# A change to a kernel

A Trainium2 kernel in raw Bass. Each change is traced through the code before it is run; then its result is given, and at the end why.

## The inputs

From the reference program:

~~~python
kernel_name = 'mk_adj_resnorm_d1_adj_r2_a3c173'
_drawn_inputs = setup_inputs
def setup_inputs(seed: int=0):
    np.random.seed(seed)
    _w = jnp.asarray
    def _rec_inputs():
        import jax
        import jax.numpy as jnp
        _gk = jax.random.key(seed)
        x = -0.006082 + 1.001 * jax.random.normal(jax.random.fold_in(_gk, 1), (128, 128, 64), jnp.float32)
        _a = jax.random.bernoulli(jax.random.fold_in(_gk, 2), 0.125, (128, 128, 128))
        _a = jnp.logical_or(_a, jnp.swapaxes(_a, -1, -2))
        _a = jnp.logical_or(_a, jnp.eye(128, dtype=bool))
        _af = _a.astype(jnp.float32)
        _af = _af * jax.random.uniform(jax.random.fold_in(_gk, 3), (128, 128, 128), jnp.float32, 0.05, 4.42607)
        adj = _af
        return (x, adj)
    x, adj = _rec_inputs()
    def _L0_gnn_setup():
        import jax, jax.numpy as jnp
        import numpy as np
        key = jax.random.key(seed)
        ks = jax.random.split(key, 6)
        B, N, F, H, O = (2, 256, 64, 192, 64)
        x = jax.random.normal(ks[0], (B, N, F), dtype=jnp.float32)
        adj = jax.random.normal(ks[1], (B, N, N), dtype=jnp.float32)
        W1 = jax.random.normal(ks[2], (2 * F, H), dtype=jnp.float32) * (1.0 / np.sqrt(2 * F))
        b1 = jax.random.normal(ks[3], (H,), dtype=jnp.float32) * 0.02
        W2 = jax.random.normal(ks[4], (H, O), dtype=jnp.float32) * (1.0 / np.sqrt(H))
        b2 = jax.random.normal(ks[5], (O,), dtype=jnp.float32) * 0.02
        return {'x': x, 'adj': adj, 'W1': W1, 'b1': b1, 'W2': W2, 'b2': b2}
    _L0_gnn_all = _L0_gnn_setup()
    _L0_gnn_in = {k: v for k, v in _L0_gnn_all.items() if k in ('W1', 'b1', 'W2', 'b2')}
    del _L0_gnn_all
    return {'x': x, 'adj': adj, 'L0_gnn_W1': _L0_gnn_in['W1'], 'L0_gnn_b1': _L0_gnn_in['b1'], 'L0_gnn_W2': _L0_gnn_in['W2'], 'L0_gnn_b2': _L0_gnn_in['b2']}
def setup_inputs(seed=0):
    import zlib
    import numpy as np
    out = dict(_drawn_inputs(seed))
    spreads = {}
    factors = {'L0_gnn_b1': 3.864}
    for name, (base, spread) in spreads.items():
        noise = np.random.default_rng([zlib.crc32(name.encode()), seed]).standard_normal(out[name].shape)
        drawn = base * np.exp(spread * noise) if base else spread * noise
        out[name] = jnp.asarray(drawn.astype(out[name].dtype))
    for name, factor in factors.items():
        out[name] = (out[name] * factor).astype(out[name].dtype)
    return out
~~~

## The kernel

This version passes the check below.

~~~python
from contextlib import ExitStack
import concourse.bass as bass
from concourse import mybir
F32 = mybir.dt.float32
F32R = mybir.dt.float32r
BF16 = mybir.dt.bfloat16
I32 = mybir.dt.int32
ALU = mybir.AluOpType
ACT = mybir.ActivationFunctionType
AX = mybir.AxisListType
def wait(engine, semaphore, count):
    if not isinstance(count, int) or count > 0:
        engine.wait_ge(semaphore, count)
def gnn_layer(nc, x, adj, W1, b1, W2, b2, out):
    B, N, F = x.shape
    H = W1.shape[1]
    O = W2.shape[1]
    P = 128
    assert N == P and W1.shape[0] == 2 * F and O == F and B % 2 == 0 and P < H <= P + F
    H2 = H - P
    PER_BANK = 2
    BANKS = 3
    CS = PER_BANK * BANKS
    C = 8
    SLOTS = C * CS
    OC = -(-(N - SLOTS) // CS)
    EPS = 1e-5
    with ExitStack() as ctx:
        def sb(name, shape, dt):
            return ctx.enter_context(nc.sbuf_tensor(name, shape, dt))
        def psum(name, shape, dt):
            return ctx.enter_context(nc.psum_tensor(name, shape, dt))
        def sem(name):
            return ctx.enter_context(nc.semaphore(name))
        ident = sb("ident", [P, P], F32)
        ident_r = sb("ident_r", [P, P], F32R)
        below = sb("below", [P, P], F32)
        below_r = sb("below_r", [P, P], F32R)
        slot_no = sb("slot_no", [P, SLOTS, P], BF16)
        w1a = sb("w1a", [F, H], F32)
        w1b = sb("w1b", [F, H], F32)
        w_uv = sb("w_uv", [F + 1, 2 * H], F32)
        w2_top = sb("w2_top", [P, O], F32)
        w2_low = sb("w2_low", [H2 + 1, O], F32)
        eps = sb("eps", [P, 1], F32)
        adj_in = sb("adj_in", [P, 2, N], F32)
        x_in = sb("x_in", [P, 2, F], F32)
        x_res = sb("x_res", [P, 2, F], F32)
        mask_t = sb("mask_t", [P, N], F32R)
        slot = sb("slot", [P, 2, N], BF16)
        max_deg = sb("max_deg", [1, 2], I32)
        x_t = sb("x_t", [F + 1, N], F32)
        uv = sb("uv", [P, 2 * H], F32)
        uv_r = [sb(f"uv_r{q}", [P, 2, 2 * H + 2], F32R) for q in range(2)]
        relu_u = sb("relu_u", [P, H], F32)
        abs_u = sb("abs_u", [P, 2, H], F32)
        pick_b = sb("pick_b", [P, C, CS * N], BF16)
        pick = [sb(f"pick{q}", [P, C, CS * N], F32R) for q in range(2)]
        part = sb("part", [P, C, H], F32)
        linear0 = sb("linear0", [P, H], F32)
        linear = sb("linear", [P, H], F32)
        acc = [sb(f"acc{q}", [P, H + 1], F32) for q in range(2)]
        over = sb("over", [P, H], F32)
        h_t = sb("h_t", [P, 2 * N], F32)
        z = sb("z", [P, F], F32)
        scrap0 = sb("scrap0", [P, F], F32)
        scrap1 = sb("scrap1", [P, F], F32)
        neg_mean = sb("neg_mean", [P, 1], F32)
        sq_sum = sb("sq_sum", [P, 1], F32)
        std = sb("std", [P, 1], F32)
        rstd = sb("rstd", [P, 1], F32)
        shift = sb("shift", [P, 1], F32)
        y = sb("y", [P, 2, F], F32)
        D = [psum(f"D{i}", [P, BANKS, 512], F32) for i in range(2)]
        pa = psum("pa", [P, 512], F32)
        pv = psum("pv", [P, 512], F32)
        s_w = sem("s_w")
        pool_const = sem("pool_const")
        const = sem("const")
        adj_in_s = [sem("adj_in_s0"), sem("adj_in_s1")]
        x_in_s = [sem("x_in_s0"), sem("x_in_s1")]
        x_res_s = [sem("x_res_s0"), sem("x_res_s1")]
        out_s = [sem("out_s0"), sem("out_s1")]
        adj_t_ready = sem("adj_t_ready")
        x_t_ready = sem("x_t_ready")
        rank_ready = sem("rank_ready")
        uv_ready = sem("uv_ready")
        mv_ready = sem("mv_ready")
        h_t_ready = sem("h_t_ready")
        y_ready = sem("y_ready")
        D_ready = sem("D_ready")
        mask_done = sem("mask_done")
        slot_done = sem("slot_done")
        picked = sem("picked")
        part_done = sem("part_done")
        deg_done = sem("deg_done")
        linear0_done = sem("linear0_done")
        linear_done = sem("linear_done")
        z_done = sem("z_done")
        rstd_done = sem("rstd_done")
        x_t_done = sem("x_t_done")
        uv_done = sem("uv_done")
        high_done = sem("high_done")
        abs_done = sem("abs_done")
        pick_done = sem("pick_done")
        h_t_done = sem("h_t_done")
        mean_done = sem("mean_done")
        sq_done = sem("sq_done")
        std_done = sem("std_done")
        shift_done = sem("shift_done")
        norm_done = sem("norm_done")
        low_done = sem("low_done")
        acc_done = sem("acc_done")
        o_pick = sem("o_pick")
        o_D = sem("o_D")
        o_step = sem("o_step")
        o_acc = sem("o_acc")
        def in_pairs(engine, graph, last=1):
            graph(0, 0)
            graph(1, 1)
            with engine.Fori(1, B // 2 - last) as i:
                graph(2 * i, 0)
                graph(2 * i + 1, 1)
            for b in range(B - 2 * last, B):
                graph(b, b % 2)
        def landed(b, q):
            return 8 * (b - q) + 16
        block = ctx.enter_context(nc.Block())
        @block.sync
        def _(sp):
            sp.dma_start(w1a[:], W1[0:F]).then_inc(s_w, 16)
            sp.dma_start(w1b[:], W1[F:2 * F]).then_inc(s_w, 16)
            sp.dma_start(w_uv[F:F + 1, 0:H], b1.rearrange("(a h) -> a h", a=1)).then_inc(s_w, 16)
            sp.dma_start(w2_top[:], W2[0:P]).then_inc(s_w, 16)
            sp.dma_start(w2_low[0:H2], W2[P:H]).then_inc(s_w, 16)
            sp.dma_start(w2_low[H2:H2 + 1], b2.rearrange("(a o) -> a o", a=1)).then_inc(s_w, 16)
            def load(b, q):
                wait(sp, adj_t_ready, b - 1)
                sp.dma_start(adj_in[:, q], adj[b]).then_inc(adj_in_s[q], 16)
                wait(sp, x_t_ready, b - 1)
                sp.dma_start(x_in[:, q], x[b]).then_inc(x_in_s[q], 16)
            def load_residual(b, q):
                wait(sp, z_done, b - 1)
                sp.dma_start(x_res[:, q], x[b]).then_inc(x_res_s[q], 16)
            def store(b, q):
                sp.wait_ge(norm_done, b + 1)
                sp.dma_start(out[b], y[:, q]).then_inc(out_s[q], 16)
            load(0, 0)
            load(1, 1)
            load_residual(0, 0)
            load(2, 0)
            def graph(b, q):
                if not isinstance(b, int) or b + 3 < B:
                    load(b + 3, 1 - q)
                if not isinstance(b, int) or b + 1 < B:
                    load_residual(b + 1, 1 - q)
                if not isinstance(b, int) or b > 0:
                    store(b - 1, 1 - q)
            in_pairs(sp, graph, last=2)
            store(B - 1, 1)
            for q in range(2):
                sp.wait_ge(out_s[q], 8 * B)
        @block.gpsimd
        def _(pool):
            nc.gpsimd.memset(ident[:], 0.0).then_inc(pool_const, 1)
            nc.gpsimd.memset(below[:], 1.0).then_inc(pool_const, 1)
            nc.gpsimd.memset(eps[:], EPS).then_inc(pool_const, 1)
            for q in range(2):
                nc.gpsimd.memset(uv_r[q][:, :, 2 * H:2 * H + 2].bitcast(F32), 0.0).then_inc(pool_const, 1)
            pool.wait_ge(pool_const, 5)
            for q in range(2):
                nc.gpsimd.memset(uv_r[q][:, 0, 2 * H:2 * H + 1].bitcast(F32), 1.0).then_inc(pool_const, 1)
            nc.gpsimd.affine_select(out=ident[:], in_=ident[:], compare_op=ALU.not_equal, fill=1.0, base=0,
                                    pattern=[[-1, P]], channel_multiplier=1).then_inc(pool_const, 1)
            nc.gpsimd.affine_select(out=below[:], in_=below[:], compare_op=ALU.is_ge, fill=0.0, base=0,
                                    pattern=[[-1, P]], channel_multiplier=1).then_inc(pool_const, 1)
            nc.gpsimd.iota(slot_no[:], [[1, SLOTS], [0, P]], base=1, channel_multiplier=0,
                           allow_small_or_imprecise_dtypes=True).then_inc(pool_const, 1)
            def low(b, q):
                pool.wait_ge(high_done, b + 1)
                nc.gpsimd.tensor_tensor(uv_r[q][:, 1, 0:2 * H], uv[:], uv_r[q][:, 0, 0:2 * H].bitcast(F32),
                                        ALU.subtract).then_inc(low_done, 1)
            def add_part(b, q, c):
                pool.wait_ge(part_done, C * b + c + 1)
                if c == 0:
                    pool.wait_ge(linear_done, b + 1)
                    wait(pool, h_t_ready, b - 1)
                    so_far = linear[:]
                else:
                    pool.wait_ge(acc_done, C * b + c)
                    so_far = acc[q][:, 0:H]
                nc.gpsimd.tensor_tensor(acc[q][:, 0:H], so_far, part[:, c], ALU.add).then_inc(acc_done, 1)
            low(0, 0)
            def graph(b, q):
                add_part(b, q, 0)
                add_part(b, q, 1)
                if not isinstance(b, int) or b + 1 < B:
                    low(b + 1, 1 - q)
                for c in range(2, C):
                    add_part(b, q, c)
            in_pairs(pool, graph)
        @block.scalar
        def _(act):
            def copy_x_t(b):
                act.wait_ge(x_t_ready, b + 1)
                wait(act, uv_ready, b)
                nc.scalar.activation(x_t[0:F, :], pa[0:F, 0:N], ACT.Copy).then_inc(x_t_done, 1)
            def copy_uv(b, q):
                act.wait_ge(uv_ready, b + 1)
                wait(act, low_done, b)
                wait(act, abs_done, b)
                nc.scalar.activation(uv[:], pa[:, 0:2 * H], ACT.Copy).then_inc(uv_done, 1)
                act.wait_ge(uv_done, b + 1)
                wait(act, D_ready, C * (b - 1) + 1)
                nc.scalar.activation(uv_r[q][:, 0, 0:2 * H], uv[:], ACT.Copy).then_inc(high_done, 1)
                wait(act, linear_done, b)
                nc.scalar.activation(relu_u[:], uv[:, 0:H], ACT.Relu)
                wait(act, part_done, C * (b - 1) + 1)
                nc.scalar.activation(abs_u[:, q], uv[:, 0:H], ACT.Abs).then_inc(abs_done, 1)
            def convert(b, q, c):
                act.wait_ge(picked, C * b + c + 1)
                nc.scalar.activation(pick[q][:, c], pick_b[:, c], ACT.Copy).then_inc(pick_done, 1)
            def copy_h_t(b):
                act.wait_ge(h_t_ready, b + 1)
                wait(act, y_ready, b)
                nc.scalar.activation(h_t[:, 0:N], pa[:, 0:N], ACT.Copy)
                nc.scalar.activation(h_t[0:H2 + 1, N:2 * N], pa[0:H2 + 1, N:2 * N], ACT.Copy).then_inc(h_t_done, 1)
            def moments(b):
                act.wait_ge(z_done, b + 1)
                nc.scalar.activation(scrap0[:], z[:], ACT.Copy, scale=-1.0 / F,
                                     accum_out=neg_mean[:]).then_inc(mean_done, 1)
                act.wait_ge(mean_done, b + 1)
                nc.scalar.activation(scrap1[:], z[:], ACT.Square, bias=neg_mean[:],
                                     accum_out=sq_sum[:]).then_inc(sq_done, 1)
                act.wait_ge(sq_done, b + 1)
                nc.scalar.activation(std[:], sq_sum[:], ACT.Sqrt, bias=eps[:], scale=1.0 / F).then_inc(std_done, 1)
            def normalise(b, q):
                act.wait_ge(rstd_done, b + 1)
                nc.scalar.activation(shift[:], neg_mean[:], ACT.Copy, scale=rstd[:]).then_inc(shift_done, 1)
                act.wait_ge(shift_done, b + 1)
                wait(act, out_s[q], landed(b, q) - 16)
                nc.scalar.activation(y[:, q], z[:], ACT.Identity, bias=shift[:],
                                     scale=rstd[:]).then_inc(norm_done, 1)
            act.wait_ge(pool_const, 10)
            copy_x_t(0)
            copy_uv(0, 0)
            for c in range(C):
                convert(0, 0, c)
            def graph(b, q):
                more = not isinstance(b, int) or b + 1 < B
                before = not isinstance(b, int) or b > 0
                if more:
                    copy_x_t(b + 1)
                    copy_uv(b + 1, 1 - q)
                if before:
                    copy_h_t(b - 1)
                if more:
                    for c in range(4):
                        convert(b + 1, 1 - q, c)
                if before:
                    moments(b - 1)
                if more:
                    for c in range(4, 6):
                        convert(b + 1, 1 - q, c)
                if before:
                    normalise(b - 1, 1 - q)
                if more:
                    for c in range(6, C):
                        convert(b + 1, 1 - q, c)
            in_pairs(act, graph)
            copy_h_t(B - 1)
            moments(B - 1)
            normalise(B - 1, 1)
        @block.vector
        def _(dve):
            dve.wait_ge(pool_const, 10)
            nc.vector.tensor_copy(ident_r[:], ident[:])
            nc.vector.tensor_copy(below_r[:], below[:])
            nc.vector.memset(x_t[F:F + 1, :], 1.0)
            nc.vector.memset(w_uv[F:F + 1, H:2 * H], 0.0)
            dve.wait_ge(s_w, 96)
            nc.vector.tensor_tensor(w_uv[0:F, 0:H], w1a[:], w1b[:], ALU.add)
            nc.vector.tensor_scalar(w_uv[0:F, H:2 * H], w1b[:], -1.0, None, ALU.mult)
            nc.vector.tensor_scalar(w2_top[:], w2_top[:], 0.5, None, ALU.mult)
            nc.vector.tensor_scalar(w2_low[:], w2_low[:], 0.5, None, ALU.mult).then_inc(const, 1)
            def make_mask(b):
                dve.wait_ge(adj_t_ready, b + 1)
                wait(dve, mv_ready, b)
                nc.vector.tensor_scalar(mask_t[:], pv[:, 0:N], 0.0, None, ALU.is_gt).then_inc(mask_done, 1)
            def number_slots(b, q):
                dve.wait_ge(rank_ready, b + 1)
                dve.wait_ge(mask_done, b + 1)
                nc.vector.tensor_tensor(slot[:, q], pv[:, 0:N], mask_t[:].bitcast(F32), ALU.mult)
                nc.vector.tensor_reduce(max_deg[0:1, q:q + 1], pv[0:1, 0:N], AX.X, ALU.max).then_inc(slot_done, 1)
            def pick_slots(b, q, c):
                dve.wait_ge(slot_done, b + 1)
                wait(dve, pick_done, C * (b - 1) + c + 1)
                nc.vector.tensor_tensor(pick_b[:, c].rearrange("p (s j) -> p s j", s=CS),
                                        slot[:, q].unsqueeze(1).to_broadcast([P, CS, N]),
                                        slot_no[:, CS * c:CS * c + CS], ALU.is_equal).then_inc(picked, 1)
            def linear_part(b, q):
                dve.wait_ge(mv_ready, b + 1)
                wait(dve, h_t_ready, b - 1)
                nc.vector.tensor_scalar(acc[q][:, H:H + 1], pv[:, H:H + 1], 2.0, None, ALU.mult).then_inc(deg_done, 1)
                dve.wait_ge(abs_done, b + 1)
                nc.vector.scalar_tensor_tensor(out=linear0[:], in0=abs_u[:, q], scalar=-float(SLOTS),
                                               in1=pv[:, 0:H], op0=ALU.mult, op1=ALU.add).then_inc(linear0_done, 1)
                dve.wait_ge(deg_done, b + 1)
                dve.wait_ge(linear0_done, b + 1)
                wait(dve, acc_done, C * (b - 1) + 1)
                nc.vector.scalar_tensor_tensor(out=linear[:], in0=relu_u[:], scalar=acc[q][:, H:H + 1],
                                               in1=linear0[:], op0=ALU.mult, op1=ALU.add).then_inc(linear_done, 1)
            def sum_abs(c, to):
                d = D[c % 2][:, :, 0:PER_BANK * H].rearrange("p b (s h) -> p h b s", s=PER_BANK)
                return nc.vector.tensor_reduce(to, d, AX.XY, ALU.add, apply_absolute_value=True)
            def sum_chunk(b, c):
                dve.wait_ge(D_ready, C * b + c + 1)
                wait(dve, acc_done, C * (b - 1) + c + 1)
                sum_abs(c, part[:, c]).then_inc(part_done, 1)
            def residual(b, q):
                dve.wait_ge(y_ready, b + 1)
                dve.wait_ge(x_res_s[q], landed(b, q))
                wait(dve, norm_done, b)
                nc.vector.tensor_tensor(z[:], pv[:, 0:F], x_res[:, q], ALU.add).then_inc(z_done, 1)
            def invert(b):
                dve.wait_ge(std_done, b + 1)
                nc.vector.reciprocal(rstd[:], std[:]).then_inc(rstd_done, 1)
            def overflow(b, q):
                most = nc.vector.value_load(max_deg[0:1, q:q + 1], min_val=0, max_val=N)
                with nc.vector.If(most > SLOTS):
                    dve.wait_ge(acc_done, C * (b + 1))
                    nc.vector.tensor_scalar(slot[:, q], slot[:, q], -float(SLOTS), None, ALU.add).then_inc(o_step, 1)
                    nc.vector.scalar_tensor_tensor(out=acc[q][:, 0:H], in0=abs_u[:, q], scalar=-float(OC * CS),
                                                   in1=acc[q][:, 0:H], op0=ALU.mult, op1=ALU.add).then_inc(o_acc, 1)
                    with dve.Fori(0, OC) as o:
                        dve.wait_ge(o_step, (OC + 1) * b + o + 1)
                        nc.vector.tensor_tensor(pick[q][:, 0].rearrange("p (s j) -> p s j", s=CS),
                                                slot[:, q].unsqueeze(1).to_broadcast([P, CS, N]),
                                                slot_no[:, 0:CS], ALU.is_equal).then_inc(o_pick, 1)
                        dve.wait_ge(o_D, OC * b + o + 1)
                        nc.vector.tensor_scalar(slot[:, q], slot[:, q], -float(CS), None, ALU.add).then_inc(o_step, 1)
                        sum_abs(0, over[:]).then_inc(o_acc, 1)
                        dve.wait_ge(o_acc, (2 * OC + 1) * b + 2 * o + 2)
                        nc.vector.tensor_tensor(acc[q][:, 0:H], acc[q][:, 0:H], over[:], ALU.add).then_inc(o_acc, 1)
                with nc.vector.Else():
                    nc.vector.sem_inc(o_step, OC + 1)
                    nc.vector.sem_inc(o_pick, OC)
                    nc.vector.sem_inc(o_acc, 2 * OC + 1)
            make_mask(0)
            number_slots(0, 0)
            for c in range(C):
                pick_slots(0, 0, c)
            linear_part(0, 0)
            def graph(b, q):
                more = not isinstance(b, int) or b + 1 < B
                before = not isinstance(b, int) or b > 0
                sum_chunk(b, 0)
                if more:
                    make_mask(b + 1)
                sum_chunk(b, 1)
                if more:
                    number_slots(b + 1, 1 - q)
                sum_chunk(b, 2)
                if more:
                    pick_slots(b + 1, 1 - q, 0)
                sum_chunk(b, 3)
                if more:
                    pick_slots(b + 1, 1 - q, 1)
                    pick_slots(b + 1, 1 - q, 2)
                sum_chunk(b, 4)
                if more:
                    linear_part(b + 1, 1 - q)
                    pick_slots(b + 1, 1 - q, 3)
                sum_chunk(b, 5)
                if before:
                    residual(b - 1, 1 - q)
                if more:
                    pick_slots(b + 1, 1 - q, 4)
                sum_chunk(b, 6)
                if more:
                    pick_slots(b + 1, 1 - q, 5)
                    pick_slots(b + 1, 1 - q, 6)
                if before:
                    invert(b - 1)
                sum_chunk(b, 7)
                if more:
                    pick_slots(b + 1, 1 - q, 7)
                overflow(b, q)
            in_pairs(dve, graph)
            residual(B - 1, 1)
            invert(B - 1)
        @block.tensor
        def _(pe):
            def transposes(b, q):
                if isinstance(b, int) and b < 3:
                    wait(pe, linear_done, b)
                    wait(pe, uv_done, b)
                wait(pe, z_done, b - 2)
                wait(pe, h_t_done, b - 2)
                pe.wait_ge(adj_in_s[q], landed(b, q))
                pe.wait_ge(x_in_s[q], landed(b, q))
                pe.transpose(pv[:, 0:N], adj_in[:, q], ident[:]).then_inc(adj_t_ready, 1)
                pe.transpose(pa[0:F, 0:N], x_in[:, q], ident[:]).then_inc(x_t_ready, 1)
            def count_neighbours(b):
                pe.wait_ge(mask_done, b + 1)
                pe.matmul(pv[:, 0:N], below_r[:], mask_t[:], start=True, stop=True).then_inc(rank_ready, 1)
            def project(b):
                pe.wait_ge(x_t_done, b + 1)
                pe.matmul(pa[:, 0:2 * H], x_t[:], w_uv[:], start=True, stop=True).then_inc(uv_ready, 1)
            def mask_times_v(b, q):
                pe.wait_ge(slot_done, b + 1)
                pe.wait_ge(high_done, b + 1)
                pe.wait_ge(low_done, b + 1)
                pe.matmul(pv[:, 0:H + 2], mask_t[:], uv_r[q][:, 0, H:2 * H + 2], start=True, stop=False)
                pe.matmul(pv[:, 0:H + 2], mask_t[:], uv_r[q][:, 1, H:2 * H + 2], start=False,
                          stop=True).then_inc(mv_ready, 1)
            def transpose_sum(b, q):
                pe.wait_ge(acc_done, C * (b + 1))
                wait(pe, uv_done, min(b + 3, B) if isinstance(b, int) else b + 3)
                pe.transpose(pa[:, 0:N], acc[q][:, 0:P], ident[:])
                pe.transpose(pa[0:H2 + 1, N:2 * N], acc[q][:, P:H + 1], ident[:]).then_inc(h_t_ready, 1)
            def project_back(b):
                pe.wait_ge(h_t_done, b + 1)
                wait(pe, linear_done, min(b + 3, B) if isinstance(b, int) else b + 3)
                pe.matmul(pv[:, 0:O], h_t[:, 0:N], w2_top[:], start=True, stop=False)
                pe.matmul(pv[:, 0:O], h_t[0:H2 + 1, N:2 * N], w2_low[:], start=False,
                          stop=True).then_inc(y_ready, 1)
            def differences(q, c, chunk):
                d = D[c % 2]
                for k in range(BANKS):
                    for part_no in range(2):
                        u = uv_r[q][:, part_no, 0:H].unsqueeze(1).to_broadcast([P, PER_BANK, H])
                        pe.matmul(d[:, k, 0:PER_BANK * H].rearrange("p (s h) -> p s h", s=PER_BANK),
                                  ident_r[:], u, start=part_no == 0, stop=False)
                for k in range(BANKS):
                    for s in range(PER_BANK):
                        one_hot = chunk[:, (PER_BANK * k + s) * N:(PER_BANK * k + s + 1) * N]
                        for part_no in range(2):
                            last = pe.matmul(d[:, k, s * H:s * H + H], one_hot, uv_r[q][:, part_no, H:2 * H],
                                             start=False, stop=s == PER_BANK - 1 and part_no == 1)
                return last
            def chunk(b, q, c):
                wait(pe, part_done, C * b + c - 1)
                pe.wait_ge(pick_done, C * b + c + 1)
                differences(q, c, pick[q][:, c]).then_inc(D_ready, 1)
            def overflow(b, q):
                most = nc.tensor.value_load(max_deg[0:1, q:q + 1], min_val=0, max_val=N)
                with nc.tensor.If(most > SLOTS):
                    with pe.Fori(0, OC) as o:
                        pe.wait_ge(o_pick, OC * b + o + 1)
                        differences(q, 0, pick[q][:, 0]).then_inc(o_D, 1)
                    pe.wait_ge(o_acc, (2 * OC + 1) * (b + 1))
                with nc.tensor.Else():
                    nc.tensor.sem_inc(o_D, OC)
            pe.wait_ge(const, 1)
            transposes(0, 0)
            count_neighbours(0)
            project(0)
            mask_times_v(0, 0)
            def graph(b, q):
                more = not isinstance(b, int) or b + 1 < B
                before = not isinstance(b, int) or b > 0
                chunk(b, q, 0)
                if more:
                    transposes(b + 1, 1 - q)
                chunk(b, q, 1)
                if more:
                    count_neighbours(b + 1)
                    project(b + 1)
                chunk(b, q, 2)
                if before:
                    transpose_sum(b - 1, 1 - q)
                chunk(b, q, 3)
                if more:
                    mask_times_v(b + 1, 1 - q)
                chunk(b, q, 4)
                if before:
                    project_back(b - 1)
                for c in range(5, C):
                    chunk(b, q, c)
                overflow(b, q)
            in_pairs(pe, graph)
            transpose_sum(B - 1, 1)
            project_back(B - 1)
_INS = ['x', 'adj', 'L0_gnn_W1', 'L0_gnn_b1', 'L0_gnn_W2', 'L0_gnn_b2']
_OUTS = [((128, 128, 64), 'float32')]
def kernel(**inputs):
    import numpy as _np
    import concourse.bacc as _bacc
    from concourse import mybir as _mybir
    from concourse.bass_utils import run_bass_kernel_spmd as _run
    nc = _bacc.Bacc("TRN2", target_bir_lowering=False, num_devices=1)
    arrays, args = {}, []
    for name in _INS:
        a = _np.ascontiguousarray(inputs[name])
        arrays[f"in_{name}_dram"] = a
        args.append(nc.dram_tensor(f"in_{name}_dram", a.shape, _mybir.dt.from_np(a.dtype), kind="ExternalInput").ap())
    for i, (shape, dtype) in enumerate(_OUTS):
        dt = _mybir.dt.from_np(_np.dtype(dtype))
        args.append(nc.dram_tensor(f"out_{i}_dram", shape, dt, kind="ExternalOutput").ap())
    gnn_layer(nc, *args)
    r = _run(nc, [arrays], core_ids=[0])
    got = tuple(r.results[0][f"out_{i}_dram"] for i in range(len(_OUTS)))
    return got[0]
~~~

## The check

Each version is built for the chip and then run in the instruction-level simulator with its race detector on. The run must end, and the outputs must be finite and agree with the reference within bounds. A version can fail by a data race, a semaphore race, a deadlock, NaN or inf, wrong values, a read of memory that it has not written, or a refusal by the build. The simulator fills memory that was never written with NaN and refuses most reads of bytes that still belong to an earlier tile.

## Change 1, to the kernel above

~~~diff
--- before.py
+++ after.py
@@ -21,9 +21,9 @@
     PER_BANK = 2
     BANKS = 3
     CS = PER_BANK * BANKS
-    C = 8
+    C = 7
     SLOTS = C * CS
-    OC = -(-(N - SLOTS) // CS)
+    OC = -(-(N - SLOTS - CS) // CS)
     EPS = 1e-5
     with ExitStack() as ctx:
         def sb(name, shape, dt):
@@ -36,7 +36,7 @@
         ident_r = sb("ident_r", [P, P], F32R)
         below = sb("below", [P, P], F32)
         below_r = sb("below_r", [P, P], F32R)
-        slot_no = sb("slot_no", [P, SLOTS, P], BF16)
+        slot_no = sb("slot_no", [P, SLOTS + CS, P], BF16)
         w1a = sb("w1a", [F, H], F32)
         w1b = sb("w1b", [F, H], F32)
         w_uv = sb("w_uv", [F + 1, 2 * H], F32)
@@ -54,9 +54,10 @@
         uv_r = [sb(f"uv_r{q}", [P, 2, 2 * H + 2], F32R) for q in range(2)]
         relu_u = sb("relu_u", [P, H], F32)
         abs_u = sb("abs_u", [P, 2, H], F32)
-        pick_b = sb("pick_b", [P, C, CS * N], BF16)
-        pick = [sb(f"pick{q}", [P, C, CS * N], F32R) for q in range(2)]
+        pick_b = sb("pick_b", [P, C + 1, CS * N], BF16)
+        pick = [sb(f"pick{q}", [P, C + 1, CS * N], F32R) for q in range(2)]
         part = sb("part", [P, C, H], F32)
+        part_x = sb("part_x", [P, H], F32)
         linear0 = sb("linear0", [P, H], F32)
         linear = sb("linear", [P, H], F32)
         acc = [sb(f"acc{q}", [P, H + 1], F32) for q in range(2)]
@@ -111,6 +112,10 @@
         norm_done = sem("norm_done")
         low_done = sem("low_done")
         acc_done = sem("acc_done")
+        x_D_ready = sem("x_D_ready")
+        x_part_done = sem("x_part_done")
+        x_less = sem("x_less")
+        x_acc_done = sem("x_acc_done")
         o_pick = sem("o_pick")
         o_D = sem("o_D")
         o_step = sem("o_step")
@@ -152,11 +157,12 @@
             def graph(b, q):
                 if not isinstance(b, int) or b + 3 < B:
                     load(b + 3, 1 - q)
+                if not isinstance(b, int) or b > 1:
+                    store(b - 2, q)
                 if not isinstance(b, int) or b + 1 < B:
                     load_residual(b + 1, 1 - q)
-                if not isinstance(b, int) or b > 0:
-                    store(b - 1, 1 - q)
             in_pairs(sp, graph, last=2)
+            store(B - 2, 0)
             store(B - 1, 1)
             for q in range(2):
                 sp.wait_ge(out_s[q], 8 * B)
@@ -174,7 +180,7 @@
                                     pattern=[[-1, P]], channel_multiplier=1).then_inc(pool_const, 1)
             nc.gpsimd.affine_select(out=below[:], in_=below[:], compare_op=ALU.is_ge, fill=0.0, base=0,
                                     pattern=[[-1, P]], channel_multiplier=1).then_inc(pool_const, 1)
-            nc.gpsimd.iota(slot_no[:], [[1, SLOTS], [0, P]], base=1, channel_multiplier=0,
+            nc.gpsimd.iota(slot_no[:], [[1, SLOTS + CS], [0, P]], base=1, channel_multiplier=0,
                            allow_small_or_imprecise_dtypes=True).then_inc(pool_const, 1)
             def low(b, q):
                 pool.wait_ge(high_done, b + 1)
@@ -190,6 +196,18 @@
                     pool.wait_ge(acc_done, C * b + c)
                     so_far = acc[q][:, 0:H]
                 nc.gpsimd.tensor_tensor(acc[q][:, 0:H], so_far, part[:, c], ALU.add).then_inc(acc_done, 1)
+            def add_extra(b, q):
+                most = nc.gpsimd.value_load(max_deg[0:1, q:q + 1], min_val=0, max_val=N)
+                with nc.gpsimd.If(most > SLOTS):
+                    pool.wait_ge(acc_done, C * (b + 1))
+                    nc.gpsimd.tensor_tensor(acc[q][:, 0:H], acc[q][:, 0:H], abs_u[:, q],
+                                            ALU.subtract).then_inc(x_less, 1)
+                    pool.wait_ge(x_less, b + 1)
+                    pool.wait_ge(x_part_done, b + 1)
+                    nc.gpsimd.tensor_tensor(acc[q][:, 0:H], acc[q][:, 0:H], part_x[:], ALU.add).then_inc(x_acc_done, 1)
+                with nc.gpsimd.Else():
+                    nc.gpsimd.sem_inc(x_less, 1)
+                    nc.gpsimd.sem_inc(x_acc_done, 1)
             low(0, 0)
             def graph(b, q):
                 add_part(b, q, 0)
@@ -198,6 +216,7 @@
                     low(b + 1, 1 - q)
                 for c in range(2, C):
                     add_part(b, q, c)
+                add_extra(b, q)
             in_pairs(pool, graph)
         @block.scalar
         def _(act):
@@ -216,9 +235,10 @@
                 wait(act, linear_done, b)
                 nc.scalar.activation(relu_u[:], uv[:, 0:H], ACT.Relu)
                 wait(act, part_done, C * (b - 1) + 1)
-                nc.scalar.activation(abs_u[:, q], uv[:, 0:H], ACT.Abs).then_inc(abs_done, 1)
+                wait(act, x_acc_done, b - 1)
+                nc.scalar.activation(abs_u[:, q], uv[:, 0:H], ACT.Abs, scale=float(CS)).then_inc(abs_done, 1)
             def convert(b, q, c):
-                act.wait_ge(picked, C * b + c + 1)
+                act.wait_ge(picked, (C + 1) * b + c + 1)
                 nc.scalar.activation(pick[q][:, c], pick_b[:, c], ACT.Copy).then_inc(pick_done, 1)
             def copy_h_t(b):
                 act.wait_ge(h_t_ready, b + 1)
@@ -244,30 +264,27 @@
             act.wait_ge(pool_const, 10)
             copy_x_t(0)
             copy_uv(0, 0)
-            for c in range(C):
+            for c in range(C + 1):
                 convert(0, 0, c)
             def graph(b, q):
                 more = not isinstance(b, int) or b + 1 < B
-                before = not isinstance(b, int) or b > 0
                 if more:
                     copy_x_t(b + 1)
                     copy_uv(b + 1, 1 - q)
-                if before:
+                if not isinstance(b, int) or b > 0:
                     copy_h_t(b - 1)
                 if more:
-                    for c in range(4):
+                    for c in range(3):
                         convert(b + 1, 1 - q, c)
-                if before:
-                    moments(b - 1)
-                if more:
-                    for c in range(4, 6):
-                        convert(b + 1, 1 - q, c)
-                if before:
-                    normalise(b - 1, 1 - q)
-                if more:
-                    for c in range(6, C):
+                if not isinstance(b, int) or b > 1:
+                    moments(b - 2)
+                    normalise(b - 2, q)
+                if more:
+                    for c in range(3, C + 1):
                         convert(b + 1, 1 - q, c)
             in_pairs(act, graph)
+            moments(B - 2)
+            normalise(B - 2, 0)
             copy_h_t(B - 1)
             moments(B - 1)
             normalise(B - 1, 1)
@@ -294,7 +311,7 @@
                 nc.vector.tensor_reduce(max_deg[0:1, q:q + 1], pv[0:1, 0:N], AX.X, ALU.max).then_inc(slot_done, 1)
             def pick_slots(b, q, c):
                 dve.wait_ge(slot_done, b + 1)
-                wait(dve, pick_done, C * (b - 1) + c + 1)
+                wait(dve, pick_done, (C + 1) * (b - 1) + c + 1)
                 nc.vector.tensor_tensor(pick_b[:, c].rearrange("p (s j) -> p s j", s=CS),
                                         slot[:, q].unsqueeze(1).to_broadcast([P, CS, N]),
                                         slot_no[:, CS * c:CS * c + CS], ALU.is_equal).then_inc(picked, 1)
@@ -303,7 +320,7 @@
                 wait(dve, h_t_ready, b - 1)
                 nc.vector.tensor_scalar(acc[q][:, H:H + 1], pv[:, H:H + 1], 2.0, None, ALU.mult).then_inc(deg_done, 1)
                 dve.wait_ge(abs_done, b + 1)
-                nc.vector.scalar_tensor_tensor(out=linear0[:], in0=abs_u[:, q], scalar=-float(SLOTS),
+                nc.vector.scalar_tensor_tensor(out=linear0[:], in0=abs_u[:, q], scalar=-float(C),
                                                in1=pv[:, 0:H], op0=ALU.mult, op1=ALU.add).then_inc(linear0_done, 1)
                 dve.wait_ge(deg_done, b + 1)
                 dve.wait_ge(linear0_done, b + 1)
@@ -325,68 +342,85 @@
             def invert(b):
                 dve.wait_ge(std_done, b + 1)
                 nc.vector.reciprocal(rstd[:], std[:]).then_inc(rstd_done, 1)
-            def overflow(b, q):
+            def spill(b, q, o):
+                dve.wait_ge(o_step, (OC + 1) * b + o + 1)
+                nc.vector.tensor_tensor(pick[q][:, 0].rearrange("p (s j) -> p s j", s=CS),
+                                        slot[:, q].unsqueeze(1).to_broadcast([P, CS, N]),
+                                        slot_no[:, 0:CS], ALU.is_equal).then_inc(o_pick, 1)
+                wait(dve, o_acc, 3 * (OC * b + o))
+                nc.vector.tensor_tensor(acc[q][:, 0:H], acc[q][:, 0:H], abs_u[:, q], ALU.subtract).then_inc(o_acc, 1)
+                dve.wait_ge(o_D, OC * b + o + 1)
+                nc.vector.tensor_scalar(slot[:, q], slot[:, q], -float(CS), None, ALU.add).then_inc(o_step, 1)
+                sum_abs(0, over[:]).then_inc(o_acc, 1)
+                dve.wait_ge(o_acc, 3 * (OC * b + o) + 2)
+                nc.vector.tensor_tensor(acc[q][:, 0:H], acc[q][:, 0:H], over[:], ALU.add).then_inc(o_acc, 1)
+            def beyond(b, q):
                 most = nc.vector.value_load(max_deg[0:1, q:q + 1], min_val=0, max_val=N)
                 with nc.vector.If(most > SLOTS):
-                    dve.wait_ge(acc_done, C * (b + 1))
-                    nc.vector.tensor_scalar(slot[:, q], slot[:, q], -float(SLOTS), None, ALU.add).then_inc(o_step, 1)
-                    nc.vector.scalar_tensor_tensor(out=acc[q][:, 0:H], in0=abs_u[:, q], scalar=-float(OC * CS),
-                                                   in1=acc[q][:, 0:H], op0=ALU.mult, op1=ALU.add).then_inc(o_acc, 1)
-                    with dve.Fori(0, OC) as o:
-                        dve.wait_ge(o_step, (OC + 1) * b + o + 1)
-                        nc.vector.tensor_tensor(pick[q][:, 0].rearrange("p (s j) -> p s j", s=CS),
-                                                slot[:, q].unsqueeze(1).to_broadcast([P, CS, N]),
-                                                slot_no[:, 0:CS], ALU.is_equal).then_inc(o_pick, 1)
-                        dve.wait_ge(o_D, OC * b + o + 1)
-                        nc.vector.tensor_scalar(slot[:, q], slot[:, q], -float(CS), None, ALU.add).then_inc(o_step, 1)
-                        sum_abs(0, over[:]).then_inc(o_acc, 1)
-                        dve.wait_ge(o_acc, (2 * OC + 1) * b + 2 * o + 2)
-                        nc.vector.tensor_tensor(acc[q][:, 0:H], acc[q][:, 0:H], over[:], ALU.add).then_inc(o_acc, 1)
+                    dve.wait_ge(x_D_ready, b + 1)
+                    wait(dve, x_acc_done, b)
+                    sum_abs(1, part_x[:]).then_inc(x_part_done, 1)
+                    with nc.vector.If(most > SLOTS + CS):
+                        dve.wait_ge(x_acc_done, b + 1)
+                        nc.vector.tensor_scalar(slot[:, q], slot[:, q], -float(SLOTS + CS), None,
+                                                ALU.add).then_inc(o_step, 1)
+                        spill(b, q, 0)
+                        with nc.vector.If(most > SLOTS + 2 * CS):
+                            with dve.Fori(1, OC) as o:
+                                spill(b, q, o)
+                        with nc.vector.Else():
+                            dve.wait_ge(o_acc, 3 * (OC * b + 1))
+                            nc.vector.sem_inc(o_step, OC - 1)
+                            nc.vector.sem_inc(o_pick, OC - 1)
+                            nc.vector.sem_inc(o_acc, 3 * (OC - 1))
+                    with nc.vector.Else():
+                        nc.vector.sem_inc(o_step, OC + 1)
+                        nc.vector.sem_inc(o_pick, OC)
+                        nc.vector.sem_inc(o_acc, 3 * OC)
                 with nc.vector.Else():
+                    nc.vector.sem_inc(x_part_done, 1)
                     nc.vector.sem_inc(o_step, OC + 1)
                     nc.vector.sem_inc(o_pick, OC)
-                    nc.vector.sem_inc(o_acc, 2 * OC + 1)
+                    nc.vector.sem_inc(o_acc, 3 * OC)
             make_mask(0)
             number_slots(0, 0)
-            for c in range(C):
+            for c in range(C + 1):
                 pick_slots(0, 0, c)
             linear_part(0, 0)
             def graph(b, q):
                 more = not isinstance(b, int) or b + 1 < B
-                before = not isinstance(b, int) or b > 0
                 sum_chunk(b, 0)
                 if more:
                     make_mask(b + 1)
                 sum_chunk(b, 1)
                 if more:
                     number_slots(b + 1, 1 - q)
+                    pick_slots(b + 1, 1 - q, 0)
+                if not isinstance(b, int) or b > 1:
+                    invert(b - 2)
                 sum_chunk(b, 2)
                 if more:
-                    pick_slots(b + 1, 1 - q, 0)
+                    pick_slots(b + 1, 1 - q, 1)
                 sum_chunk(b, 3)
                 if more:
-                    pick_slots(b + 1, 1 - q, 1)
+                    linear_part(b + 1, 1 - q)
                     pick_slots(b + 1, 1 - q, 2)
                 sum_chunk(b, 4)
                 if more:
-                    linear_part(b + 1, 1 - q)
                     pick_slots(b + 1, 1 - q, 3)
+                    pick_slots(b + 1, 1 - q, 4)
                 sum_chunk(b, 5)
-                if before:
-                    residual(b - 1, 1 - q)
-                if more:
-                    pick_slots(b + 1, 1 - q, 4)
-                sum_chunk(b, 6)
                 if more:
                     pick_slots(b + 1, 1 - q, 5)
                     pick_slots(b + 1, 1 - q, 6)
-                if before:
-                    invert(b - 1)
-                sum_chunk(b, 7)
+                sum_chunk(b, 6)
                 if more:
                     pick_slots(b + 1, 1 - q, 7)
-                overflow(b, q)
+                beyond(b, q)
+                if not isinstance(b, int) or b > 0:
+                    residual(b - 1, 1 - q)
             in_pairs(dve, graph)
+            invert(B - 2)
             residual(B - 1, 1)
             invert(B - 1)
         @block.tensor
@@ -416,6 +450,7 @@
                           stop=True).then_inc(mv_ready, 1)
             def transpose_sum(b, q):
                 pe.wait_ge(acc_done, C * (b + 1))
+                pe.wait_ge(x_acc_done, b + 1)
                 wait(pe, uv_done, min(b + 3, B) if isinstance(b, int) else b + 3)
                 pe.transpose(pa[:, 0:N], acc[q][:, 0:P], ident[:])
                 pe.transpose(pa[0:H2 + 1, N:2 * N], acc[q][:, P:H + 1], ident[:]).then_inc(h_t_ready, 1)
@@ -440,17 +475,36 @@
                                              start=False, stop=s == PER_BANK - 1 and part_no == 1)
                 return last
             def chunk(b, q, c):
-                wait(pe, part_done, C * b + c - 1)
-                pe.wait_ge(pick_done, C * b + c + 1)
+                if c == 0:
+                    wait(pe, part_done, C * b)
+                elif c == 1:
+                    wait(pe, x_part_done, b)
+                else:
+                    pe.wait_ge(part_done, C * b + c - 1)
+                pe.wait_ge(pick_done, (C + 1) * b + c + 1)
                 differences(q, c, pick[q][:, c]).then_inc(D_ready, 1)
-            def overflow(b, q):
+            def spill(b, q, o):
+                pe.wait_ge(o_pick, OC * b + o + 1)
+                differences(q, 0, pick[q][:, 0]).then_inc(o_D, 1)
+            def beyond(b, q):
                 most = nc.tensor.value_load(max_deg[0:1, q:q + 1], min_val=0, max_val=N)
                 with nc.tensor.If(most > SLOTS):
-                    with pe.Fori(0, OC) as o:
-                        pe.wait_ge(o_pick, OC * b + o + 1)
-                        differences(q, 0, pick[q][:, 0]).then_inc(o_D, 1)
-                    pe.wait_ge(o_acc, (2 * OC + 1) * (b + 1))
+                    pe.wait_ge(part_done, C * b + C - 1)
+                    pe.wait_ge(pick_done, (C + 1) * b + C + 1)
+                    differences(q, 1, pick[q][:, C]).then_inc(x_D_ready, 1)
+                    with nc.tensor.If(most > SLOTS + CS):
+                        spill(b, q, 0)
+                        with nc.tensor.If(most > SLOTS + 2 * CS):
+                            with pe.Fori(1, OC) as o:
+                                spill(b, q, o)
+                        with nc.tensor.Else():
+                            pe.wait_ge(o_acc, 3 * (OC * b + 1))
+                            nc.tensor.sem_inc(o_D, OC - 1)
+                        pe.wait_ge(o_acc, 3 * OC * (b + 1))
+                    with nc.tensor.Else():
+                        nc.tensor.sem_inc(o_D, OC)
                 with nc.tensor.Else():
+                    nc.tensor.sem_inc(x_D_ready, 1)
                     nc.tensor.sem_inc(o_D, OC)
             pe.wait_ge(const, 1)
             transposes(0, 0)
@@ -473,12 +527,11 @@
                 chunk(b, q, 3)
                 if more:
                     mask_times_v(b + 1, 1 - q)
-                chunk(b, q, 4)
+                for c in range(4, C):
+                    chunk(b, q, c)
+                beyond(b, q)
                 if before:
                     project_back(b - 1)
-                for c in range(5, C):
-                    chunk(b, q, c)
-                overflow(b, q)
             in_pairs(pe, graph)
             transpose_sum(B - 1, 1)
             project_back(B - 1)
~~~

### Trace

1. Hunks in order.
- Constants: `C` 8→7, so `SLOTS` = 42 and `OC` = ceil((128-42-6)/6) = 14. `slot_no` has 48 rows.
- `pick_b` and `pick` get C+1 = 8 chunks. `part` shrinks to 7. `part_x` [128,192] is new.
- Semaphores `x_D_ready`, `x_part_done`, `x_less`, `x_acc_done` are new.
- Sync: `store` now trails by two graphs.
- Pool: iota over 48 rows, and new `add_extra` after the seven `add_part` calls.
- Scalar: `abs_u` is scaled by `CS` and waits on `x_acc_done`; `picked` counts by 8; `moments`/`normalise` move to `b - 2`, after three converts.
- Vector: pick counts by 8, `linear0` scalar `-C`, `overflow` becomes `spill`/`beyond`, `invert(b - 2)` moves after `pick_slots(..., 0)`, and `residual(b-1)` goes after `beyond`.
- Tensor: `transpose_sum` waits on `x_acc_done`; `chunk` waits differ; `beyond` is new; `project_back` goes last.

2. Space. `pick_b` and `pick` keep eight chunks and `slot_no` keeps 48 rows, so they do not grow. `part` loses 768 bytes and `part_x` adds 768. The total does not change.

3. Values. `abs_u` = 6|u|. `linear0` subtracts 7·6|u| = 42|u|, matching 42 slots. `add_extra` subtracts another 6|u| when chunk 7 is used, and each `spill` subtracts 6|u|. An empty slot in a chunk contributes |u|, so the subtraction cancels it. `slot` is lowered by 48 before the first spill, and 48 + 14·6 = 132 covers 128. This closes.

4. PSUM halves. Regular chunks use D[0],D[1],D[0],... with c=6 on D[0]; the extra one uses D[1]. `beyond` waits `part_done` 7b+6, which is `sum_chunk(b,5)`, the last reader of D[1]. The next graph's chunk 0 waits `part_done` 7b, the reader of D[0], and chunk 1 waits `x_part_done` b, the reader of D[1]. A spill into D[0] needs `o_pick`, which DVE raises after `sum_chunk(b,6)`. The Tensor side then waits `o_acc` 3·14·(b+1) when spills occur. Closed.

5. Conditional counts. `o_step`: 1 + 14 per graph on the full path; 1+1 plus 13 on the one-spill path; 15 in the two Else branches. `o_pick` gives 14 and `o_acc` 42 on every path. `o_D` is 14 on every path. `x_D_ready`, `x_part_done`, `x_less` and `x_acc_done` give one per graph on every path. No count is short.

6. Does the new Pool access use legal memory? `add_extra` reads `acc`, `abs_u` and `part_x`, all SBUF. `part_x` is written by `sum_abs(1, part_x[:])` before `x_part_done`, which Pool awaits. Its reuse is held by `wait(dve, x_acc_done, b)`. Closed. `abs_u[:, q]` is next overwritten by `copy_uv(b+2)`, which waits `x_acc_done` ≥ b+1. That closes Pool's read; the `part_done` 7(b+1)+1 wait puts it after DVE's spills.

7. Is `max_deg` protected from reuse now that Pool loads it too? `add_extra(0,0)` loads column 0 after five further adds, c = 2 to 6. `number_slots(2,0)` on DVE rewrites column 0 in graph 1, after `sum_chunk(1,1)`, which of Pool's work waits directly only for `acc_done` ≥ 2. Its `rank_ready` wait leads to `count_neighbours(2)`, after `chunk(1,1)`, which waits `x_part_done` 1 and `pick_done` 10. `mv_ready` 2 reaches back only to Pool's `low(1)`, issued before `add_part(0,2)`. When `most` exceeds 48, DVE waits `x_acc_done` 1, which orders the load; otherwise no printed wait does. So this write-after-read is unordered on ordinary paths. On timing, the load normally comes first: Pool has five short adds while DVE must pass graph 1's first chunks. It is a possible race, and whether the detector counts a register load as a memory read is not settled here.

8. Late-pipeline order of Scalar against Vector. Scalar, graph(b), for b > 1 with more:
`for c in range(3): convert(b + 1, 1 - q, c)`, then `moments(b - 2)`, `normalise(b - 2, q)`.
Vector, graph(b): `sum_chunk(b, 0)`, `make_mask`, `sum_chunk(b, 1)`, `number_slots(b + 1, 1 - q)`, `pick_slots(b + 1, 1 - q, 0)`, then `invert(b - 2)`; `pick_slots(..., 1)` follows `sum_chunk(b, 2)`, and `pick_slots(..., 2)` follows `sum_chunk(b, 3)`.
Can the two meet? `invert` waits `std_done` ≥ b-1, raised only by `moments(b - 2)`. That comes after `convert(b+1,1)` and `convert(b+1,2)`, which wait for picks 1 and 2.

9. Numbers by hand. Graph 0 and graph 1 skip `moments` and `invert`, since `b > 1` is false. The loop `Fori(1, 63)` starts with graph(2, 0).
- `picked` so far: 8 before the loop, 8 in graph 0, 8 in graph 1, making 24. In graph 2, `pick_slots(3,1,0)` makes 25.
- Vector then does `invert(0)`: `dve.wait_ge(std_done, 1)`. `std_done` is still 0, because `moments(0)` is first issued in Scalar's graph 2.
- Scalar in graph 2: `convert(3,1,0)` waits `picked` ≥ 25 and passes; `convert(3,1,1)` waits 8·3+1+1 = 26. `picked` is 25.
- The 26th increment is `pick_slots(3,1,1)`, behind `invert(0)` on Vector's stream. The first `std_done` increment is behind `convert(3,1,1)` and `convert(3,1,2)` on Scalar's stream.
Each engine has its own instruction stream and stops at its wait, and ScalarE and VectorE queues are strict FIFO by the Trainium skill, so neither can go round. The cycle closes whatever the data.

10. Could something else raise `std_done` or `picked`? `std_done` appears only in `moments`; `picked` only in `pick_slots`. No `sem_inc` touches either. The old order avoided the cycle: four converts came before `moments`, and `invert` stood after picks 0 to 6.

11. Do the engines reach graph 2? Vector's graph 1 ends with `residual(0)`, which needs `y_ready` 1 from `project_back(0)` at the end of Tensor's graph 1. That needs `h_t_done` 1 from Scalar's `copy_h_t(0)`, ahead of graph 1's converts and fed by `transpose_sum(0)` after `chunk(1,2)`; `linear_done` 3 comes from `linear_part(2)`, earlier on Vector. `norm_done` for b = 0 is no wait. Graph 1 completes. `transpose_sum(0)` also needs `uv_done` 3, from `copy_uv(2)`, ahead of `copy_h_t(0)`. `z_done` 1 is met, so the hang in graph 2 does not depend on it.

12. Sync: `store(b - 2)` sits before `load_residual(b + 1)`, which waits `z_done` b; `residual(b-1)` closes that without the store's follow-on. Nothing earlier blocks.

13. Weighing. The Vector/Scalar cycle at graph 2 is met on every schedule: `invert(0)` waits for `moments(0)`, which waits for picks behind `invert(0)`. The unordered `max_deg` reload arises one graph earlier but depends on the path and on what the detector tracks. The forecast is a deadlock, with a data race as the alternative.

Verdict before the run: it deadlocks (chance of passing: 2 in 100).

### Result

The version failed with a data race.

~~~text
RaceCondition: Single-core race (core 0)
WRITE(max_deg) without proper synchronization with prior op READ(max_deg) which is Pool_sequencer instruction #62, but this WRITE is only synchronized with Pool_sequencer instructions through #51.
Prior Instruction I-255 :  PL TensorLoad out=[R[Pool_tmp_load_max_deg_254]] in=[dt.int32@max_deg_set+1:[[2, 1], [1, 1]]] 
Current Instruction I-1169 : DVE TensorReduce out=[dt.int32@max_deg_set+1:[[2, 1], [1, 1]]] in=[dt.float32@pv_set:[[512, 1], [1, 128]]] op=AluOpType.max axis=AxisListType.X  update:S[slot_done]++1
~~~

## Trying a fix

Step 7 found the race: offset 1 is column 1, so Pool's #62 (I-255) is `add_extra(1, 1)`'s load and I-1169 is `number_slots(3, 1)`, synchronised only through #51. It needs `x_acc_done` at `b - 1`. Steps 8 and 9's cycle remains: `invert` must follow pick 2.

~~~diff
--- before.py
+++ after.py
@@ -307,4 +307,5 @@
             def number_slots(b, q):
                 dve.wait_ge(rank_ready, b + 1)
+                wait(dve, x_acc_done, b - 1)
                 dve.wait_ge(mask_done, b + 1)
                 nc.vector.tensor_tensor(slot[:, q], pv[:, 0:N], mask_t[:].bitcast(F32), ALU.mult)
@@ -397,13 +398,13 @@
                     number_slots(b + 1, 1 - q)
                     pick_slots(b + 1, 1 - q, 0)
+                sum_chunk(b, 2)
+                if more:
+                    pick_slots(b + 1, 1 - q, 1)
+                sum_chunk(b, 3)
+                if more:
+                    linear_part(b + 1, 1 - q)
+                    pick_slots(b + 1, 1 - q, 2)
                 if not isinstance(b, int) or b > 1:
                     invert(b - 2)
-                sum_chunk(b, 2)
-                if more:
-                    pick_slots(b + 1, 1 - q, 1)
-                sum_chunk(b, 3)
-                if more:
-                    linear_part(b + 1, 1 - q)
-                    pick_slots(b + 1, 1 - q, 2)
                 sum_chunk(b, 4)
                 if more:
~~~

Both branches of `add_extra(b - 2)` raise `x_acc_done` after its load, so the new wait orders the rewrite of either column. It depends only on Vector's earlier `beyond`, so it adds no cycle. `invert(b - 2)` now follows picks 0 to 2, which Scalar's converts before `moments(b - 2)` need; `normalise` gates no later pick of that graph. Counts and space stay. The rare spill branches, not reached before, are the main remaining risk. Chance of passing: 88 in 100.

The patched version passed the check.

The run confirms that the two edits together pass; neither was tested alone, and the patched version was not run on a chip. The new wait cures the race, but also holds the `slot` multiply, which needs no such order. "It depends only on Vector's earlier `beyond`" is false: Pool's adds also wait on Tensor's `h_t_ready`, though in earlier graphs. "not reached before" is not shown, nor whether spills ran.

## Why change 1 failed

An engine that reloads a reused buffer needs an order from that load to the buffer's next write. In the passing kernel only Vector and Tensor loaded `max_deg`. Vector's own load preceded the write in program order, and Tensor's preceded `count_neighbours`, whose `rank_ready` Vector awaits.

The chip would be exposed: the Trainium skill's overview calls unsynchronised concurrent access a real hazard. Pool could take another graph's degree and the wrong branch, though the late order is improbable.

The trace in hindsight. Step 7 found the missing order but checked only column 0 in graph 1, left open "whether the detector counts a register load as a memory read", and called the race possible; step 13 then ranked it below the hang. Step 13 itself placed the column 0 write one graph ahead of the hang, so only the doubt about path and detector put the race second. Running the same lines one graph on would have shown a second such pair ahead of the hang: in Vector's graph 2, `number_slots(b + 1, 1 - q)` stands before `pick_slots(b + 1, 1 - q, 0)` and `invert(b - 2)`. An unordered SBUF read needs no unlucky timing to be reported. Why the column 0 pair was not reported first is not pinned; a degree above 48 in graph 0 would order it.

The cycle of steps 8 to 10 recounts correctly, but no run showed it, since the race stopped the first run before it. The patched version lacks it: `invert(b - 2)` now follows picks 0 to 2, the only picks of that graph that Scalar's converts ahead of `moments(b - 2)` wait for. The copies also ahead of it wait for nothing behind `invert(b - 2)`.

To carry over. When a change gives another engine a register load of a reused buffer, find the wait by which the buffer's next writer learns of that load. Where a hang is also found, place both on the writer's stream before ranking them.
